# Reworked layout of the split high/low product operands: h taken straight from the transposed buffer, only beta·h transposed back, with new row buffers and semaphores

A Trainium2 kernel in raw Bass, reviewed for correctness before it was run.

## The reference

~~~python
import numpy as np
import jax
import jax.numpy as jnp
def _softmax(x, axis=-1):
    return jax.nn.softmax(x, axis=axis)
def _gelu(x):
    return jax.nn.gelu(x, approximate=True)
def _silu(x):
    return jax.nn.silu(x)
def _sigmoid(x):
    return jax.nn.sigmoid(x)
def _layernorm(x, axis=-1, eps=1e-05):
    m = jnp.mean(x, axis=axis, keepdims=True)
    v = jnp.var(x, axis=axis, keepdims=True)
    return (x - m) / jnp.sqrt(v + eps)
def _scatter_add(tgt, idx, src, axis=0):
    return tgt.at[idx].add(src)
def _segment_sum(src, seg, n):
    return jax.ops.segment_sum(src, seg, n)
kernel_name = 'mk_lm_tower_d1_tok_ids4096_r4_e9ab71'
def setup_inputs(seed: int=0):
    np.random.seed(seed)
    _w = jnp.asarray
    def _rec_inputs():
        import jax
        import jax.numpy as jnp
        _rk = jax.random.key(seed)
        x = jax.random.randint(jax.random.fold_in(_rk, 1), (16, 1024), 0, 1024, jnp.int32)
        return x
    x = _rec_inputs()
    def _L0_tok_setup():
        import jax, jax.numpy as jnp
        import numpy as np
        BLOCK_SIZE = 16
        VOCAB = 1024
        N_EMBD = 64
        N_EMBD2 = 64
        B, T = (32, 256)
        def _shifted_indices(idx):
            shifts = []
            cur = idx
            for _ in range(BLOCK_SIZE):
                shifts.append(cur)
                cur = jnp.roll(cur, 1, axis=1).at[:, 0].set(VOCAB)
            return jnp.stack(shifts, 0)
        key = jax.random.key(seed)
        k1, k2, k3, k4 = jax.random.split(key, 4)
        idx = jax.random.randint(k1, (B, T), 0, VOCAB)
        wte = jax.random.normal(k2, (VOCAB + 1, N_EMBD), jnp.float32) * 0.02
        fan1 = BLOCK_SIZE * N_EMBD
        w1 = jax.random.normal(k3, (fan1, N_EMBD2), jnp.float32) / np.sqrt(fan1).astype(np.float32)
        b1 = jnp.zeros((N_EMBD2,), jnp.float32)
        w2 = jax.random.normal(k4, (N_EMBD2, VOCAB), jnp.float32) / np.sqrt(N_EMBD2).astype(np.float32)
        b2 = jnp.zeros((VOCAB,), jnp.float32)
        return {'idx': idx, 'wte': wte, 'w1': w1, 'b1': b1, 'w2': w2, 'b2': b2}
    _L0_tok_all = _L0_tok_setup()
    _L0_tok_in = {k: v for k, v in _L0_tok_all.items() if k in ('wte', 'w1', 'b1', 'w2', 'b2')}
    del _L0_tok_all
    def _L0_attn_setup():
        import jax, jax.numpy as jnp
        import numpy as np
        import math
        FACTOR = 1
        key = jax.random.key(seed)
        x = jax.random.normal(key, (8, 128, 1024), dtype=jnp.float32)
        return {'x': x}
    _L0_attn_all = _L0_attn_setup()
    _L0_attn_in = {k: v for k, v in _L0_attn_all.items() if k in ()}
    del _L0_attn_all
    def _L0_ffn_setup():
        import jax, jax.numpy as jnp
        import numpy as np
        key = jax.random.key(seed)
        k = jax.random.split(key, 6)
        x = jax.random.normal(k[0], (4, 512, 1024), jnp.float32)
        W = jax.random.normal(k[1], (1024, 1024), jnp.float32) * 0.02
        bias = jax.random.normal(k[2], (1024,), jnp.float32) * 0.02
        A = jax.random.normal(k[3], (16, 16, 1024), jnp.float32) * 0.02
        Bf = jax.random.normal(k[4], (16, 1024, 16), jnp.float32) * 0.02
        coeffs = jax.random.uniform(k[5], (16,), jnp.float32)
        scales = jnp.full((16,), 0.5, jnp.float32)
        return {'x': x, 'W': W, 'bias': bias, 'A': A, 'Bf': Bf, 'coeffs': coeffs, 'scales': scales}
    _L0_ffn_all = _L0_ffn_setup()
    _L0_ffn_in = {k: v for k, v in _L0_ffn_all.items() if k in ('W', 'bias', 'A', 'Bf', 'coeffs', 'scales')}
    del _L0_ffn_all
    return {'x': x, 'L0_tok_wte': _L0_tok_in['wte'], 'L0_tok_w1': _L0_tok_in['w1'], 'L0_tok_b1': _L0_tok_in['b1'], 'L0_tok_w2': _L0_tok_in['w2'], 'L0_tok_b2': _L0_tok_in['b2'], 'L0_ffn_W': _L0_ffn_in['W'], 'L0_ffn_bias': _L0_ffn_in['bias'], 'L0_ffn_A': _L0_ffn_in['A'], 'L0_ffn_Bf': _L0_ffn_in['Bf'], 'L0_ffn_coeffs': _L0_ffn_in['coeffs'], 'L0_ffn_scales': _L0_ffn_in['scales']}
def reference(x, L0_tok_wte, L0_tok_w1, L0_tok_b1, L0_tok_w2, L0_tok_b2, L0_ffn_W, L0_ffn_bias, L0_ffn_A, L0_ffn_Bf, L0_ffn_coeffs, L0_ffn_scales):
    import jax
    import jax.numpy as jnp
    def _L0_tok_ref(idx, wte, w1, b1, w2, b2):
        import jax, jax.numpy as jnp
        import numpy as np
        BLOCK_SIZE = 16
        VOCAB = 1024
        N_EMBD = 64
        N_EMBD2 = 64
        B, T = (32, 256)
        def _shifted_indices(idx):
            shifts = []
            cur = idx
            for _ in range(BLOCK_SIZE):
                shifts.append(cur)
                cur = jnp.roll(cur, 1, axis=1).at[:, 0].set(VOCAB)
            return jnp.stack(shifts, 0)
        sh = _shifted_indices(idx)
        emb = wte[sh]
        bsz, t = idx.shape
        x = jnp.transpose(emb, (1, 2, 0, 3)).reshape(bsz, t, BLOCK_SIZE * N_EMBD)
        h = jnp.tanh(x @ w1 + b1)
        logits = h @ w2 + b2
        return logits
    def _L0_attn_ref(x):
        import jax, jax.numpy as jnp
        import numpy as np
        import math
        FACTOR = 1
        B, C, L = x.shape
        xh = x[:, None]
        f = jnp.fft.rfft(xh, axis=-1)
        corr = jnp.fft.irfft(f * jnp.conj(f), n=L, axis=-1)
        top_k = int(FACTOR * math.log(L))
        weights, delay = jax.lax.top_k(corr, top_k)
        tmp_corr = jax.nn.softmax(weights, axis=-1)
        init_index = jnp.arange(L)
        idx = (init_index[None, None, None, None, :] + delay[..., None]) % L
        pattern = jnp.take_along_axis(xh[:, :, :, None, :], idx, axis=-1)
        delays_agg = jnp.sum(pattern * tmp_corr[..., None], axis=-2)
        return delays_agg[:, 0]
    def _L0_ffn_ref(x, W, bias, A, Bf, coeffs, scales):
        import jax, jax.numpy as jnp
        import numpy as np
        out = jnp.einsum('bsd,od->bso', x, W) + bias
        xa = jnp.einsum('bsd,erd->ebsr', x, A)
        w = coeffs * scales
        upd = jnp.einsum('ebsr,eor,e->bso', xa, Bf, w)
        return out + upd
    h = _L0_tok_ref(x, L0_tok_wte, L0_tok_w1, L0_tok_b1, L0_tok_w2, L0_tok_b2)
    h = h + _L0_attn_ref(_layernorm(h, axis=-1))
    h = h + _L0_ffn_ref(_layernorm(h, axis=-1), L0_ffn_W, L0_ffn_bias, L0_ffn_A, L0_ffn_Bf, L0_ffn_coeffs, L0_ffn_scales)
    return h
_drawn_inputs = setup_inputs
def setup_inputs(seed=0):
    import zlib
    import numpy as np
    out = dict(_drawn_inputs(seed))
    spreads = {'L0_tok_b1': (0.0, 0.1), 'L0_tok_b2': (0.0, 0.1), 'L0_ffn_scales': (0.5, 0.2)}
    factors = {'L0_ffn_bias': 3.63}
    for name, (base, spread) in spreads.items():
        noise = np.random.default_rng([zlib.crc32(name.encode()), seed]).standard_normal(out[name].shape)
        drawn = base * np.exp(spread * noise) if base else spread * noise
        out[name] = jnp.asarray(drawn.astype(out[name].dtype))
    for name, factor in factors.items():
        out[name] = (out[name] * factor).astype(out[name].dtype)
    return out
~~~

## The kernel before

This version passed the check below.

Parts that the change does not touch are left out, as marked.

~~~python
import numpy as np
import concourse.bass as bass
from concourse import mybir
from concourse.alu_op_type import AluOpType as ALU
from contextlib import ExitStack
F32 = mybir.dt.float32
F32R = mybir.dt.float32r
I32 = mybir.dt.int32
U32 = mybir.dt.uint32
ACT = mybir.ActivationFunctionType
AX = mybir.AxisListType
P = 128
NSEQ, T, L = 16, 1024, 1024
E = 64
J = 16
VOCAB = 1024
NT = T // P
NE, R = 16, 16
ER = NE * R
KC = L // P
HALF = T // 2
EPS = 1e-5
GAP = 112.0
TOPK = 6
PAD = J
SPAN = PAD + T
XW = 32
NX = 8
def ge(eng, sem, count):
    if not isinstance(count, int) or count > 0:
        eng.wait_ge(sem, count)
# ... lines 32 to 35 left out
def tower_kernel(nc, ids, wte, w1, b1, w2, b2, wT, bias, aT, bfT, coeffs, scales,
                 ident, dft, idft, acf, lags, out, force_general=False):
    ctx = ExitStack()
    with ctx:
        def sb(name, shape, dt=F32):
            return ctx.enter_context(nc.sbuf_tensor(name, shape, dt))
        def ps(name, shape):
            return ctx.enter_context(nc.psum_tensor(name, shape, F32))
        def sem(name):
            return ctx.enter_context(nc.semaphore(name))
        xbar_twice = nc.dram_tensor("xbar_twice", (2 * L,), F32, kind="Internal").ap()
# ... lines 47 to 65 left out
        et_hl = [sb(f"et_hl{p}", [P, SPAN], F32R) for p in range(2)]
        et_hh = [sb(f"et_hh{p}", [P, SPAN + 8], F32R) for p in range(2)]
        hT = [sb(f"hT{p}", [P, T]) for p in range(2)]
        u_hi = [sb(f"u_hi{p}", [P, T], F32R) for p in range(2)]
        u_lo = [sb(f"u_lo{p}", [P, T], F32R) for p in range(2)]
        xT = [sb(f"xT{p}", [P, 2 * P], F32R) for p in range(2)]
        a_sb = [sb(f"a_sb{p}", [P, NT]) for p in range(2)]
        mean_sb = [sb(f"mean_sb{p}", [P, NT]) for p in range(2)]
        u_row = sb("u_row", [P, NT, 2 * E + 1])
        odd = sb("odd", [P, T + 1])
        x_row = sb("x_row", [P, NT, XW], F32R)
        prod = sb("prod", [P, NT, E + 1])
        var = sb("var", [P, NT])
        lin = sb("lin", [P, NT])
        cert = sb("cert", [P, NT])
# ... lines 81 to 102 left out
        w2cT = obuf[:, 0, 1, 0:KC * (E + 1)].rearrange("p (c n) -> p c n", c=KC)
        xa_sb = obuf[0:E + 1, 1, 0, 0:ER]
        xaT_sb = obuf[:, 1, 0, ER:ER + 2 * (E + 1)].rearrange("p (c n) -> p c n", c=2)
        g_hT = odd[:, 0:T]
        er_ld = obuf[:, 1, 0, 512:516]
        xbar_rows = xT[0][0:KC, 0:P]
        w2_hi, b_hi, b_lo = u_hi[1][0:E + 1, :], u_hi[1][E:E + 1, :], u_lo[1][E:E + 1, :]
        bias_hi, bias_lo = u_hi[1][0:1, :], u_lo[1][0:1, :]
        g_hi, g_lo = u_hi[1][96:97, :], u_lo[1][96:97, :]
        def hankel(c):
            tile = (P * c + 512) > L
            return extra[tile][:, P * c - 512 * tile:P * c - 512 * tile + 512]
        g_hT = odd[:, 0:T]
        er_ld = obuf[:, 1, 0, 512:516]
        o_ps = ps("o_ps", [P, 4, 512])
        conv_ps = ps("conv_ps", [P, 512])
        et_ps = ps("et_ps", [P, 512])
        sum_ps = ps("sum_ps", [P, 512])
        mix_ps = ps("mix_ps", [P, 512])
        def et_tiles(dst, odd_tiles):
            return dst[0:E, PAD:SPAN].rearrange("p (j two n) -> p j two n", two=2, n=P)[:, :, odd_tiles, :]
        def y_view(hh):
            return (mix_ps, sum_ps)[hh][:, 0:4 * (E + 3)].rearrange("p (i n) -> p i n", i=4)
        ids_in, pad_in, w1_in, b1_in, consts_in, w2_in, small_in, aT_in, bfT_in, hankel_in = (
            sem(n) for n in ("ids_in", "pad_in", "w1_in", "b1_in", "consts_in", "w2_in", "small_in", "aT_in", "bfT_in", "hankel_in"))
        wT_in = [sem(f"wT_in{n}") for n in range(KC // 2)]
        zeros_set = sem("zeros_set")
        pads_hi = sem("pads_hi")
        pads_set = sem("pads_set")
# ... lines 132 to 171 left out
        var_ready = sem("var_ready")
        cert_step = sem("cert_step")
        scal_step = sem("scal_step")
        u_ready = sem("u_ready")
        x_step = sem("x_step")
        x_ready = sem("x_ready")
        ut_done = sem("ut_done")
        hi_kept = sem("hi_kept")
        lo_kept = sem("lo_kept")
        xt_done = sem("xt_done")
        xt_kept = sem("xt_kept")
        o_done = sem("o_done")
        oa_kept = sem("oa_kept")
# ... lines 185 to 196 left out
        FIRST = 4
# ... lines 198 to 213 left out
        def _(sp):
            sp.dma_start(ids_sb[:, :], ids).then_inc(ids_in, 16)
            sp.dma_start(w2c[0:E, :], w2).then_inc(w2_in, 16)
            sp.dma_start(w2c[E:E + 1, :], b2).then_inc(w2_in, 16)
            sp.dma_start(ident_sb[:, :], ident).then_inc(consts_in, 16)
            sp.dma_start(b1_col[:, :], b1).then_inc(b1_in, 16)
            for half in range(2):
# ... lines 221 to 240 left out
            sp.wait_ge(extra_zeroed, 1)
            sp.wait_ge(w_set, 3)
            for n, row in ((0, b_hi), (1, b_lo), (5, bias_hi), (6, bias_lo), (7, bias_hi)):
                sp.dma_start(extra[0][n:n + 1, :].bitcast(F32), row.bitcast(F32)).then_inc(row0_in, 16)
            sp.wait_ge(w_set, 4)
            for n, row in ((2, g_hi), (3, g_lo), (4, g_hi)):
                sp.dma_start(extra[0][n:n + 1, :].bitcast(F32), row.bitcast(F32)).then_inc(row0_in, 16)
            sp.wait_ge(row0_in, 16 * NX)
            for i in range(1, 4):
                sp.dma_start(extra[i][XW * i:XW * i + NX, :].bitcast(F32), extra[0][0:NX, :].bitcast(F32)).then_inc(rows_in, 16)
            def step(g, u, front, mid, back):
                if back:
                    c = 2 * (g - 1) + u
# ... lines 254 to 273 left out
            with sp.If(need != 0):
                with sp.Fori(0, NSEQ * NT) as t:
                    for n, (src, used, count) in enumerate((
# ... lines 277 to 279 left out
                        dst, rows = (table[:, 0, :], src) if n == 2 else (table, src.rearrange("(c p) n -> p c n", p=P))
                        sp.dma_start(dst, rows).then_inc(g_table_in, 16)
                        wait_alone(sp, g_table_in, 96 * t + 16 * n + 16, sp_passed)
                    sp.wait_ge(g_dve, 10 * t + 10)
# ... lines 284 to 286 left out
        def _(pool):
# ... lines 288 to 298 left out
            for i in range(NT):
                gather_rows(0, i)
            pool.memset(x_row[:, :, :].bitcast(F32), 0.0)
            pool.memset(minus_half[:, :], -0.5)
            pool.memset(g_ones[:, :], 1.0)
            pool.memset(cert_max[:, :], -3.0e38)
            pool.memset(u_row[:, :, 2 * E:2 * E + 1], 1.0).then_inc(zeros_set, 1)
            pool.wait_ge(zeros_set, 1)
            pool.memset(x_row[:, :, 0:2].bitcast(F32), 1.0).then_inc(zeros_set, 1)
            def step(g, u, front, mid, back, last=False):
                a, b = 2 * g + u, 2 * g + u - 1
                more = front and not last
                if more:
# ... lines 312 to 319 left out
                if mid:
# ... lines 321 to 325 left out
                    wait_alone(pool, scal_step, 7 * b + 2, pool_passed)
                    pool.tensor_scalar(a_sb[pb][:, :], inv_std[:, :], 1.0, None, ALU.add).then_inc(scal_step, 1)
                    wait_alone(pool, scal_step, 7 * b + 3, pool_passed)
                    pool.tensor_tensor(a_sq[:, :], a_sb[pb][:, :], a_sb[pb][:, :], ALU.mult).then_inc(scal_step, 1)
                    wait_alone(pool, scal_step, 7 * b + 4, pool_passed)
                    pool.tensor_tensor(var2[:, :], a_sq[:, :], var[:, :], ALU.mult).then_inc(scal_step, 1)
                    wait_alone(pool, scal_step, 7 * b + 5, pool_passed)
                    pool.tensor_scalar(var2_eps[:, :], var2[:, :], EPS, None, ALU.add).then_inc(scal_step, 1)
                    wait_alone(pool, scal_step, 7 * b + 6, pool_passed)
                    pool.tensor_tensor(beta[:, :], var2_eps[:, :], minus_half[:, :], ALU.pow).then_inc(scal_step, 1)
                    if in_step(1, g, u):
                        pool.wait_ge(g_done, 1)
                    pool.wait_ge(h_ready, b + 1)
                    pool.tensor_copy(h_all[:, bass.ds(NT * E * b, NT * E)].rearrange("p (i e) -> p i e", i=NT),
                                     u_row[:, :, E:2 * E]).then_inc(h_saved, 1)
                if more:
                    for i in range(NT // 2, NT):
                        gather_rows(1 - u, i)
            for k in range(FIRST):
                step(k // 2, k % 2, True, k >= 1, k >= 2)
            with pool.Fori(FIRST // 2, NSEQ // 2 - 1) as g:
# ... lines 347 to 361 left out
        def _(act):
            act.wait_ge(b1_in, 16)
            nc.scalar.activation(hbar[0:E, :], b1_col[:, 0:1].to_broadcast([E, P]), ACT.Tanh).then_inc(hbar_set, 1)
            act.wait_ge(w2T_done, 1)
            for n, bank in enumerate((sum_ps, mix_ps)):
                nc.scalar.copy(w2cT[:, 4 * n:4 * n + 4, :],
                               bank[:, 0:4 * (E + 1)].rearrange("p (c n) -> p c n", c=4)).then_inc(w2T_kept, 1)
            act.wait_ge(w1_in, 32)
            nc.scalar.copy(shift_hi[:, :, :], w1_ld).then_inc(shift_hi_set, 1)
            def tile_out(c, pc, i):
                q = i // 2
                if i % 2 == 0:
                    ge(act, stored[q], 16 * c)
                act.wait_ge(o_done, NT * c + i + 1)
                nc.scalar.activation(obuf[:, q, i % 2, 0:512], o_ps[:, 2 * (i % 2), :], ACT.Identity,
                                     bias=mean_sb[pc][:, i:i + 1], scale=a_sb[pc][:, i:i + 1]).then_inc(oa_kept, 1)
            def step(g, u, front, mid, back):
                a, b, c = 2 * g + u, 2 * g + u - 1, 2 * (g - 1) + u
                pb = 1 - u
                def keep_et_hi():
                    act.wait_ge(et_done, a + 1)
                    for odd_tiles in range(2):
                        nc.scalar.copy(et_tiles(et_hl[u], odd_tiles), et_ps[E * odd_tiles:E * odd_tiles + E, :].rearrange(
                            "p (j n) -> p j n", n=P)).then_inc(et_hi_kept, 1)
                def keep_et_back():
                    act.wait_ge(et_hi_kept, 2 * a + 2)
                    nc.scalar.copy(et_hh[u][E:P, PAD + 8:PAD + 8 + T], et_hl[u][0:E, PAD:SPAN].bitcast(F32)).then_inc(et_back_kept, 1)
                def keep_odd(hh):
                    act.wait_ge(conv_done, 2 * a + hh + 1)
                    ge(act, shifts_added, 2 * a + hh)
                    n = HALF - hh
                    nc.scalar.copy(odd[0:E, HALF * hh + 1:HALF * hh + 1 + n], conv_ps[E:P, 0:n]).then_inc(odd_kept, 1)
                def take_tanh(hh):
                    act.wait_ge(shifts_added, 2 * a + hh + 1)
                    cols = slice(HALF * hh, HALF * (hh + 1))
                    nc.scalar.activation(hT[u][0:E, cols], hT[u][0:E, cols], ACT.Tanh,
                                         bias=b1_col[:, 0:1]).then_inc(tanh_done, 1)
                if back:
                    tile_out(c, u, 0)
                if mid:
                    act.wait_ge(h_done, b + 1)
                    ge(act, h_saved, b)
                    nc.scalar.copy(u_row[:, :, E:2 * E],
                                   sum_ps[:, :].rearrange("p (i e) -> p i e", i=NT)).then_inc(h_ready, 1)
                if front:
                    keep_et_hi()
                if back:
                    tile_out(c, u, 1)
                if front:
                    keep_et_back()
                if in_step(0, g, u):
                    act.wait_ge(pad_conv_done, 1)
                    nc.scalar.copy(odd[0:E, 0:1], conv_ps[E:P, 0:1]).then_inc(pad_conv_kept, 1)
                if back:
                    tile_out(c, u, 2)
                    tile_out(c, u, 3)
                if in_step(1, g, u):
                    act.wait_ge(g_done, 1)
                    nc.scalar.copy(g_hi, o_ps[E:E + 1, 0:2, :].rearrange("p a n -> p (a n)")).then_inc(g_hi_set, 1)
                if front:
                    keep_odd(0)
                if back:
                    tile_out(c, u, 4)
                if front:
                    take_tanh(0)
                if back:
                    tile_out(c, u, 5)
                if back and not front:
                    tile_out(c, u, 6)
                if mid:
                    for hh, bank in enumerate((sum_ps, mix_ps)):
                        act.wait_ge(ut_done, 2 * b + hh + 1)
                        nc.scalar.copy(u_hi[pb][:, HALF * hh:HALF * (hh + 1)], bank[:, :]).then_inc(hi_kept, 1)
                    act.wait_ge(xt_done, b + 1)
                    nc.scalar.copy(xT[pb][:, :], et_ps[:, 0:2 * P]).then_inc(xt_kept, 1)
                if front:
                    keep_odd(1)
                if front:
                    take_tanh(1)
# ... lines 441 to 444 left out
            steps(act, step, lambda: None, lambda: None)
            act.wait_ge(flag_set, 1)
            need = act.value_load(flag[0:1, 0:1], min_val=0, max_val=1)
            with act.If(need != 0):
                with act.Fori(0, NSEQ * NT) as t:
                    act.wait_ge(g_pe, 11 * t + 1)
                    nc.scalar.copy(g_hT[0:E + 1, 0:P], mix_ps[0:E + 1, 0:P]).then_inc(g_act, 1)
                    act.wait_ge(g_pe, 11 * t + 3)
                    nc.scalar.copy(hT[1][:, :], o_ps[:, 2:4, :].rearrange("p a n -> p (a n)")).then_inc(g_act, 1)
                    act.wait_ge(g_pe, 11 * t + 4)
                    spec = gathered[0][:, :, :].rearrange("p i n -> p (i n)")
                    nc.scalar.copy(spec, o_ps[:, 0:2, :].rearrange("p a n -> p (a n)"))
                    nc.scalar.activation(gathered[1][:, :, :].rearrange("p i n -> p (i n)"),
                                         o_ps[:, 0:2, :].rearrange("p a n -> p (a n)"), ACT.Square).then_inc(g_act, 1)
                    act.wait_ge(g_dve, 10 * t + 4)
                    nc.scalar.activation(g_row[:, 16:16 + TOPK], g_row[:, 8:8 + TOPK], ACT.Exp, bias=g_row[:, 3:4],
                                         accum_out=g_row[:, 2:3]).then_inc(g_act, 1)
                    act.wait_ge(g_pe, 11 * t + 6)
                    nc.scalar.copy(hT[1][:, :], o_ps[:, 2:4, :].rearrange("p a n -> p (a n)")).then_inc(g_act, 1)
                    act.wait_ge(g_pe, 11 * t + 7)
                    nc.scalar.copy(gathered[1][:, :, :].rearrange("p i n -> p (i n)"),
                                   o_ps[:, 0:2, :].rearrange("p a n -> p (a n)")).then_inc(g_act, 1)
                    act.wait_ge(g_pe, 11 * t + 9)
                    nc.scalar.copy(hT[1][:, :], o_ps[:, 2:4, :].rearrange("p a n -> p (a n)")).then_inc(g_act, 1)
        @block.vector
        def _(dve):
            for tile in (hbar, hT[0], hT[1]):
                nc.vector.memset(tile[E:E + 1, :], 1.0).then_inc(ones_set, 1)
            dve.wait_ge(w2_in, 32)
            nc.vector.reduce_sum(w2mean[:, :], w2c[:, :], AX.X).then_inc(w2_sum, 1)
            dve.wait_ge(w2_sum, 1)
            nc.vector.tensor_scalar(w2mean[:, :], w2mean[:, :], 1.0 / L, None, ALU.mult).then_inc(w2_mean, 1)
            dve.wait_ge(w2_mean, 1)
            nc.vector.tensor_scalar(w2c[:, :], w2c[:, :], w2mean[:, 0:1], None, ALU.subtract).then_inc(w2_centred, 1)
            dve.wait_ge(pad_in, 16)
            for p in range(2):
                nc.vector.tensor_copy(et_hh[p][0:E, 0:PAD], pad_col[:, 0:1].to_broadcast([E, PAD]))
                nc.vector.tensor_copy(et_hh[p][E:P, 0:PAD + 8], pad_col[:, 0:1].to_broadcast([E, PAD + 8]))
                nc.vector.tensor_copy(et_hl[p][0:E, 0:PAD], pad_col[:, 0:1].to_broadcast([E, PAD])).then_inc(pads_hi, 1)
            dve.wait_ge(pads_hi, 2)
            for p in range(2):
                nc.vector.tensor_tensor(et_hl[p][E:P, 0:PAD], pad_col[:, 0:1].to_broadcast([E, PAD]),
                                        et_hl[p][0:E, 0:PAD].bitcast(F32), ALU.subtract).then_inc(pads_set, 1)
            dve.wait_ge(shift_hi_set, 1)
            for half in range(2):
                rows, js = slice(E * half, E * half + E), slice(J // 2 * half, J // 2 * (half + 1))
                nc.vector.tensor_tensor(shift_lo[rows, :, :], w1_ld[rows, js, :], shift_hi[rows, js, :].bitcast(F32),
                                        ALU.subtract).then_inc(shift_set, 1)
            dve.wait_ge(mom_done, 1)
            nc.vector.tensor_copy(moments[:, E + 1:E + 2], w2mean[:, :])
# ... lines 495 to 514 left out
            def keep_xa():
                dve.wait_ge(small_in, 48)
                nc.vector.tensor_tensor(er_w[:, :], er_ld[:, 0:2], er_ld[:, 2:4], ALU.mult).then_inc(xa_kept, 1)
                dve.wait_ge(xa_done, 1)
                nc.vector.tensor_copy(xa_sb, sum_ps[0:E + 1, 0:ER]).then_inc(xa_kept, 1)
            def least_gap():
                dve.wait_ge(acf_done, 1)
                nc.vector.reduce_max(verdict[0:1, 1:2], o_ps[0:1, 2, :], AX.X).then_inc(acf_kept, 1)
                dve.wait_ge(acf_kept, 1)
                nc.vector.scalar_tensor_tensor(verdict[0:1, 2:3], o_ps[0:1, 3, 0:1], 1.0 - 1.0 / 512, verdict[0:1, 1:2],
                                               ALU.mult, ALU.subtract).then_inc(acf_kept, 1)
            def weight_halves():
                nc.vector.tensor_copy(w_hi[E:P, :], w2c[0:E, :])
                nc.vector.tensor_copy(w2_hi, w2c[:, :]).then_inc(w_hi_set, 1)
                dve.wait_ge(w_hi_set, 1)
                nc.vector.tensor_tensor(w_lo[E:P, :], w2c[0:E, :], w2_hi[0:E, :].bitcast(F32), ALU.subtract).then_inc(w_set, 1)
                nc.vector.tensor_tensor(b_lo, w2c[E:E + 1, :], b_hi.bitcast(F32), ALU.subtract).then_inc(w_set, 1)
                dve.wait_ge(w_set, 1)
                nc.vector.tensor_copy(bias_hi, bias_row[:, :]).then_inc(w_hi_set, 1)
                dve.wait_ge(w_hi_set, 2)
                nc.vector.tensor_tensor(bias_lo, bias_row[:, :], bias_hi.bitcast(F32), ALU.subtract).then_inc(w_set, 1)
            gw = o_ps[0:E, 0:2, :].rearrange("p a n -> p (a n)")
            gb = o_ps[E:E + 1, 0:2, :].rearrange("p a n -> p (a n)")
            def g_hi_halves():
                dve.wait_ge(g_done, 1)
                nc.vector.tensor_copy(w_hi[0:E, :], gw).then_inc(w_hi_set, 1)
                dve.wait_ge(g_hi_set, 1)
                nc.vector.tensor_tensor(g_lo, gb, g_hi.bitcast(F32), ALU.subtract).then_inc(w_set, 1)
            def g_lo_half():
                dve.wait_ge(w_hi_set, 3)
                nc.vector.tensor_tensor(w_lo[0:E, :], gw, w_hi[0:E, :].bitcast(F32), ALU.subtract).then_inc(w_set, 1)
            def give_verdict():
                dve.wait_ge(v_pool, 1)
                nc.vector.scalar_tensor_tensor(verdict[0:1, 5:6], verdict[0:1, 0:1], 4.0 * L, verdict[0:1, 4:5], ALU.mult,
                                               ALU.add).then_inc(v_dve, 1)
                dve.wait_ge(v_dve, 2)
                nc.vector.tensor_scalar(verdict[0:1, 6:7], verdict[0:1, 2:3], 0.98, -2 * GAP * EPS, ALU.mult,
# ... lines 552 to 557 left out
            def step(g, u, front, mid, back):
                a, b, c = 2 * g + u, 2 * g + u - 1, 2 * (g - 1) + u
                pb = 1 - u
                if not front and not mid:
                    dve.wait_ge(cert_step, 3 * NSEQ)
                    nc.vector.reduce_max(verdict[:, 3:4], cert_max[:, :], AX.X).then_inc(v_dve, 1)
                def keep_et_lo():
                    for odd_tiles in range(2):
                        dve.wait_ge(et_hi_kept, 2 * a + odd_tiles + 1)
                        lo = et_hl[u][E:P, PAD:SPAN].rearrange("p (j two n) -> p j two n", two=2, n=P)[:, :, odd_tiles, :]
                        nc.vector.tensor_tensor(lo, et_ps[E * odd_tiles:E * odd_tiles + E, :].rearrange("p (j n) -> p j n", n=P),
                                                et_tiles(et_hl[u], odd_tiles).bitcast(F32), ALU.subtract).then_inc(et_lo_kept, 1)
                def keep_et_top():
                    dve.wait_ge(et_hi_kept, 2 * a + 2)
                    nc.vector.tensor_copy(et_hh[u][0:E, PAD:SPAN], et_hl[u][0:E, PAD:SPAN].bitcast(F32)).then_inc(et_top_kept, 1)
                def add_shifts(hh):
                    dve.wait_ge(odd_kept, 2 * a + hh + 1)
                    cols = slice(HALF * hh, HALF * (hh + 1))
                    nc.vector.tensor_tensor(hT[u][0:E, cols], conv_ps[0:E, :], odd[0:E, cols], ALU.add).then_inc(shifts_added, 1)
                def variance(hh):
                    tiles = slice(4 * hh, 4 * hh + 4)
                    dve.wait_ge(h_ready, b + 1)
                    dve.wait_ge(y_done, 2 * b + hh + 1)
                    y = y_view(hh)
                    nc.vector.tensor_tensor(prod[:, tiles, :], y[:, :, 0:E + 1], u_row[:, tiles, E:2 * E + 1],
                                            ALU.mult).then_inc(prod_ready, 1)
                    nc.vector.tensor_copy(mean_sb[pb][:, tiles], y[:, :, E + 1])
                    nc.vector.tensor_copy(lin[:, tiles], y[:, :, E + 2])
                    dve.wait_ge(prod_ready, 2 * b + hh + 1)
                    nc.vector.tensor_reduce(var[:, tiles], prod[:, tiles, :], AX.X, ALU.add).then_inc(var_ready, 1)
                def scale_h():
                    dve.wait_ge(scal_step, 7 * b + 7)
                    nc.vector.tensor_tensor(u_row[:, :, 0:E], u_row[:, :, E:2 * E],
                                            beta[:, :].unsqueeze(2).to_broadcast([P, NT, E]), ALU.mult).then_inc(u_ready, 1)
                    nc.vector.reciprocal(inv_a[:, :], a_sb[pb][:, :]).then_inc(x_step, 1)
                    nc.vector.tensor_copy(x_row[:, :, 2:4], beta[:, :].unsqueeze(2).to_broadcast([P, NT, 2])).then_inc(x_step, 1)
                    dve.wait_ge(x_step, 3 * b + 1)
                    nc.vector.tensor_copy(x_row[:, :, 5:7], inv_a[:, :].unsqueeze(2).to_broadcast([P, NT, 2])).then_inc(x_step, 1)
                    dve.wait_ge(x_step, 3 * b + 2)
                    nc.vector.tensor_tensor(x_row[:, :, 4], beta[:, :], x_row[:, :, 2].bitcast(F32), ALU.subtract)
                    dve.wait_ge(x_step, 3 * b + 3)
                    nc.vector.tensor_tensor(x_row[:, :, 7], inv_a[:, :], x_row[:, :, 5].bitcast(F32),
                                            ALU.subtract).then_inc(x_ready, 1)
                if back:
                    tile_out(c, u, 0)
# ... lines 603 to 620 left out
                    nc.vector.tensor_scalar(cert[:, :], var[:, :], 2 * GAP + 4 * L, None, ALU.mult).then_inc(cert_step, 1)
                    dve.wait_ge(cert_step, 3 * b + 1)
                    nc.vector.scalar_tensor_tensor(cert[:, :], lin[:, :], -8.0 * L, cert[:, :], ALU.mult,
                                                   ALU.add).then_inc(cert_step, 1)
                    dve.wait_ge(cert_step, 3 * b + 2)
                    nc.vector.tensor_tensor(cert_max[:, :], cert_max[:, :], cert[:, :], ALU.max).then_inc(cert_step, 1)
                if in_step(1, g, u):
                    least_gap()
                    weight_halves()
                    scale_h()
                    g_hi_halves()
                if front:
                    add_shifts(0)
# ... lines 634 to 639 left out
                if mid and not in_step(1, g, u):
                    scale_h()
                if not front and not mid:
                    give_verdict()
                if back:
                    tile_out(c, u, 5)
                if back and not front:
                    tile_out(c, u, 6)
                if mid:
                    for hh, bank in enumerate((sum_ps, mix_ps)):
                        dve.wait_ge(hi_kept, 2 * b + hh + 1)
                        cols = slice(HALF * hh, HALF * (hh + 1))
                        nc.vector.tensor_tensor(u_lo[pb][:, cols], bank[:, :], u_hi[pb][:, cols].bitcast(F32),
                                                ALU.subtract).then_inc(lo_kept, 1)
                if in_step(0, g, u):
                    keep_xa()
                if front:
                    add_shifts(1)
                if back and front:
                    tile_out(c, u, 6)
# ... lines 660 to 666 left out
                                            None, ALU.mult).then_inc(xa_kept, 1)
            steps(dve, step, after_step0, lambda: None)
            dve.wait_ge(flag_set, 1)
            need = dve.value_load(flag[0:1, 0:1], min_val=0, max_val=1)
            with dve.If(need != 0):
                ab0, ab1 = hT[0][:, :], hT[1][:, :]
                rows = u_row[:, :, :].rearrange("p i n -> p (i n)")[:, 0:L]
                spec_x, spec_w = (gathered[n][:, :, :].rearrange("p i n -> p (i n)") for n in range(2))
                left, right = (o_ps[:, n:n + 2, :].rearrange("p a n -> p (a n)") for n in (0, 2))
                lag_row = obuf[:, 0, 0, :]
                LINKS = 26
                with dve.Fori(0, NSEQ * NT) as t:
                    count = [0]
# ... lines 680 to 689 left out
                    link(nc.vector.tensor_copy(prod[:, 0, 0:E], h_all[:, bass.ds(E * t, E)]))
                    nc.vector.memset(prod[:, 0, E:E + 1], 1.0).then_inc(g_dve, 1)
                    dve.wait_ge(g_pe, 11 * t + 2)
                    variance_eps(left, 0)
                    link(nc.vector.tensor_copy(g_row[:, 6:7], sum_ps[:, 0:1]))
                    link(nc.vector.tensor_scalar(rows, left, g_row[:, 6:7], None, ALU.add))
                    dve.wait_ge(g_pool, 2 * t + 1)
                    nc.vector.tensor_scalar(ab0, left, g_mv[:, 0:1], g_row[:, 1:2], ALU.subtract, ALU.mult).then_inc(g_dve, 1)
                    dve.wait_ge(g_pe, 11 * t + 5)
                    link(nc.vector.tensor_copy(ab0, right))
# ... lines 700 to 730 left out
                    dve.wait_ge(g_pool, 2 * t + 2)
                    nc.vector.tensor_scalar(ab0, rows, g_mv[:, 0:1], g_row[:, 5:6], ALU.subtract, ALU.mult).then_inc(g_dve, 1)
                    dve.wait_ge(g_pe, 11 * t + 10)
                    for n in range(2):
# ... lines 735 to 737 left out
                    dve.wait_ge(g_pe, 11 * t + 11)
                    nc.vector.tensor_tensor(g_hT[:, :], rows, left, ALU.add).then_inc(g_dve, 1)
                    dve.wait_ge(g_stored, 16 * t + 16)
                    assert count[0] == LINKS, count
        @block.tensor
        def _(pe):
# ... lines 744 to 775 left out
            def xbar_by_rows():
                pe.wait_ge(mom_kept, 4)
                tr(o_ps[0:KC, 0, 0:P], xbar_col[:, :], ident_sb[:, :]).then_inc(mom_done, 1)
            def xa_product():
                pe.wait_ge(aT_in, 16)
# ... lines 781 to 801 left out
                last.then_inc(acf_done, 1)
            def step(g, u, front, mid, back):
                a, b, c = 2 * g + u, 2 * g + u - 1, 2 * (g - 1) + u
                pb = 1 - u
                def tile_product(i):
                    if i == 0:
                        pe.wait_ge(hi_kept, 2 * c + 2)
                        pe.wait_ge(lo_kept, 2 * c + 2)
                        pe.wait_ge(xt_kept, c + 1)
                    if i == 1 and in_step(2, g, u):
                        pe.wait_ge(rows_in, 48)
                    ge(pe, oa_kept, NT * c + i - 1)
                    ge(pe, ov_kept, NT * c + i - 1)
                    cols = slice(P * i, P * (i + 1))
                    factors = ((u_hi[u][:, cols], w_hi), (u_lo[u][:, cols], w_hi), (u_hi[u][:, cols], w_lo),
# ... lines 817 to 822 left out
                def transpose_rows():
                    pe.wait_ge(rows_gathered[u], 16 * NT * (g + 1))
                    ge(pe, et_lo_kept, 2 * a)
                    ge(pe, xt_kept, a - 1)
                    for j in range(NT // 2):
                        last = tr(et_ps[:, P * j:P * (j + 1)],
                                  gathered[u][:, 2 * j:2 * j + 2, :].rearrange("p i e -> p (i e)"), ident_sb[:, :])
                    last.then_inc(et_done, 1)
                def transpose_h():
                    ge(pe, hi_kept, 2 * b - 1)
                    ge(pe, lo_kept, 2 * b - 1)
                    wait_alone(pe, tanh_done, 2 * b + 2, pe_passed)
                    for i in range(NT):
                        last = tr(sum_ps[:, E * i:E * (i + 1)], hT[pb][0:E, P * i:P * (i + 1)], ident_sb[0:E, 0:E])
                    last.then_inc(h_done, 1)
                def moments_of(hh):
                    if hh == 0 and in_step(1, g, u):
                        pe.wait_ge(xa_kept, 4)
                    elif hh == 0:
                        ge(pe, hi_kept, 2 * b)
                        ge(pe, lo_kept, 2 * b)
                    else:
                        pe.wait_ge(h_ready, b + 1)
                    y = y_view(hh)
                    for i in range(4):
                        col = HALF * hh + P * i
                        last = mm(y[:, i, :], hT[pb][0:E + 1, col:col + P], moments[:, :], start=True, stop=True)
                    last.then_inc(y_done, 1)
                def conv_half(hh):
                    if in_step(0, g, u):
                        pe.wait_ge(pad_conv_kept, 1)
                    if hh == 0:
                        pe.wait_ge(et_lo_kept, 2 * a + 2)
                        pe.wait_ge(et_top_kept, a + 1)
                        pe.wait_ge(et_back_kept, a + 1)
                    ge(pe, shifts_added, 2 * a + hh)
                    conv(u, PAD + HALF * hh, HALF).then_inc(conv_done, 1)
                if back:
                    tile_product(0)
# ... lines 862 to 888 left out
                    tile_product(4)
                    tile_product(5)
                if back and not front:
                    tile_product(6)
                if mid:
                    pe.wait_ge(u_ready, b + 1)
                    for hh, bank in enumerate((sum_ps, mix_ps)):
                        for i in range(4):
                            last = tr(bank[:, P * i:P * (i + 1)], u_row[:, 4 * hh + i, 0:2 * E], ident_sb[:, :])
                        last.then_inc(ut_done, 1)
                    pe.wait_ge(x_ready, b + 1)
                    ge(pe, et_lo_kept, 2 * (a + front))
                    for hh in range(2):
                        last = tr(et_ps[:, P * hh:P * (hh + 1)],
                                  x_row[:, 4 * hh:4 * hh + 4, :].bitcast(F32).rearrange("p i x -> p (i x)"), ident_sb[:, :])
                    last.then_inc(xt_done, 1)
                if front:
# ... lines 906 to 915 left out
            def after_step1():
                pe.wait_ge(w_set, 5)
                pe.wait_ge(acf_kept, 2)
                pe.wait_ge(row0_in, 16 * NX)
# ... lines 920 to 923 left out
            with pe.If(need != 0):
# ... lines 925 to 932 left out
                def spectrum():
# ... lines 934 to 937 left out
                    last.then_inc(g_pe, 1)
                def rows_from(dst, lhsT):
                    for n in range(2):
                        for c in range(KC):
# ... lines 942 to 944 left out
                with pe.Fori(0, NSEQ * NT) as t:
                    pe.wait_ge(g_dve, 10 * t + 1)
                    tr(mix_ps[0:E + 1, 0:P], prod[:, 0, :], ident_sb[:, :]).then_inc(g_pe, 1)
                    pe.wait_ge(g_act, 7 * t + 1)
                    for n in range(2):
                        mm(left[:, 512 * n:512 * (n + 1)], g_hT[0:E + 1, 0:P], w2c[:, 512 * n:512 * (n + 1)], start=True, stop=True)
                    mm(sum_ps[:, 0:1], g_hT[0:E + 1, 0:P], w2mean[:, :], start=True, stop=True).then_inc(g_pe, 1)
                    pe.wait_ge(g_dve, 10 * t + 3)
                    transpose_all()
# ... lines 954 to 985 left out
def kernel(**inputs):
# ... lines 987 to 999 left out
    arrays = {
# ... lines 1001 to 1011 left out
        "lags": np.tile(np.arange(L, dtype=np.float32), (P, 1)),
# ... lines 1013 to 1015 left out
    args = {n: nc.dram_tensor(f"in_{n}", v.shape, mybir.dt.from_np(v.dtype), kind="ExternalInput").ap()
            for n, v in arrays.items()}
    out = nc.dram_tensor("out", (NSEQ, T, L), F32, kind="ExternalOutput").ap()
# ... lines 1019 to 1022 left out
~~~

## The change

The stationary operand of the output product holds two 64-row halves, h and beta·h. The change copies the h half directly from `hT` into partitions 0:E. It sends only beta·h through the tensor engine, two token tiles per 128×128 transpose, so four transposes into one bank replace eight into two. The weight halves swap partitions to match. `u_row` becomes a flat `u_rows` split into `h_row` with its ones column and a contiguous `bh_row`, and `mix_ps` no longer takes part in the transposes.

~~~diff
--- before.py
+++ after.py
@@ -70,9 +70,11 @@
         u_lo = [sb(f"u_lo{p}", [P, T], F32R) for p in range(2)]
         xT = [sb(f"xT{p}", [P, 2 * P], F32R) for p in range(2)]
         a_sb = [sb(f"a_sb{p}", [P, NT]) for p in range(2)]
         mean_sb = [sb(f"mean_sb{p}", [P, NT]) for p in range(2)]
-        u_row = sb("u_row", [P, NT, 2 * E + 1])
+        u_rows = sb("u_rows", [P, NT * (2 * E + 1)])
+        h_row = u_rows[:, 0:NT * (E + 1)].rearrange("p (i n) -> p i n", i=NT)
+        bh_row = u_rows[:, NT * (E + 1):].rearrange("p (i e) -> p i e", i=NT)
         odd = sb("odd", [P, T + 1])
         x_row = sb("x_row", [P, NT, XW], F32R)
         prod = sb("prod", [P, NT, E + 1])
         var = sb("var", [P, NT])
@@ -105,9 +107,9 @@
         xaT_sb = obuf[:, 1, 0, ER:ER + 2 * (E + 1)].rearrange("p (c n) -> p c n", c=2)
         g_hT = odd[:, 0:T]
         er_ld = obuf[:, 1, 0, 512:516]
         xbar_rows = xT[0][0:KC, 0:P]
-        w2_hi, b_hi, b_lo = u_hi[1][0:E + 1, :], u_hi[1][E:E + 1, :], u_lo[1][E:E + 1, :]
+        b_hi, b_lo = u_hi[1][E:E + 1, :], u_lo[1][E:E + 1, :]
         bias_hi, bias_lo = u_hi[1][0:1, :], u_lo[1][0:1, :]
         g_hi, g_lo = u_hi[1][96:97, :], u_lo[1][96:97, :]
         def hankel(c):
             tile = (P * c + 512) > L
@@ -118,10 +120,12 @@
         conv_ps = ps("conv_ps", [P, 512])
         et_ps = ps("et_ps", [P, 512])
         sum_ps = ps("sum_ps", [P, 512])
         mix_ps = ps("mix_ps", [P, 512])
-        def et_tiles(dst, odd_tiles):
-            return dst[0:E, PAD:SPAN].rearrange("p (j two n) -> p j two n", two=2, n=P)[:, :, odd_tiles, :]
+        def tiles_of(seq, odd_tiles):
+            return seq.rearrange("p (j two n) -> p j two n", two=2, n=P)[:, :, odd_tiles, :]
+        def pair_bank(bank, odd_tiles):
+            return bank[E * odd_tiles:E * odd_tiles + E, :].rearrange("p (j n) -> p j n", n=P)
         def y_view(hh):
             return (mix_ps, sum_ps)[hh][:, 0:4 * (E + 3)].rearrange("p (i n) -> p i n", i=4)
         ids_in, pad_in, w1_in, b1_in, consts_in, w2_in, small_in, aT_in, bfT_in, hankel_in = (
             sem(n) for n in ("ids_in", "pad_in", "w1_in", "b1_in", "consts_in", "w2_in", "small_in", "aT_in", "bfT_in", "hankel_in"))
@@ -174,8 +178,10 @@
         scal_step = sem("scal_step")
         u_ready = sem("u_ready")
         x_step = sem("x_step")
         x_ready = sem("x_ready")
+        h_hi_kept = sem("h_hi_kept")
+        h_lo_kept = sem("h_lo_kept")
         ut_done = sem("ut_done")
         hi_kept = sem("hi_kept")
         lo_kept = sem("lo_kept")
         xt_done = sem("xt_done")
@@ -301,9 +307,9 @@
             pool.memset(x_row[:, :, :].bitcast(F32), 0.0)
             pool.memset(minus_half[:, :], -0.5)
             pool.memset(g_ones[:, :], 1.0)
             pool.memset(cert_max[:, :], -3.0e38)
-            pool.memset(u_row[:, :, 2 * E:2 * E + 1], 1.0).then_inc(zeros_set, 1)
+            pool.memset(h_row[:, :, E:E + 1], 1.0).then_inc(zeros_set, 1)
             pool.wait_ge(zeros_set, 1)
             pool.memset(x_row[:, :, 0:2].bitcast(F32), 1.0).then_inc(zeros_set, 1)
             def step(g, u, front, mid, back, last=False):
                 a, b = 2 * g + u, 2 * g + u - 1
@@ -336,9 +342,9 @@
                     if in_step(1, g, u):
                         pool.wait_ge(g_done, 1)
                     pool.wait_ge(h_ready, b + 1)
                     pool.tensor_copy(h_all[:, bass.ds(NT * E * b, NT * E)].rearrange("p (i e) -> p i e", i=NT),
-                                     u_row[:, :, E:2 * E]).then_inc(h_saved, 1)
+                                     h_row[:, :, 0:E]).then_inc(h_saved, 1)
                 if more:
                     for i in range(NT // 2, NT):
                         gather_rows(1 - u, i)
             for k in range(FIRST):
@@ -380,10 +386,10 @@
                 pb = 1 - u
                 def keep_et_hi():
                     act.wait_ge(et_done, a + 1)
                     for odd_tiles in range(2):
-                        nc.scalar.copy(et_tiles(et_hl[u], odd_tiles), et_ps[E * odd_tiles:E * odd_tiles + E, :].rearrange(
-                            "p (j n) -> p j n", n=P)).then_inc(et_hi_kept, 1)
+                        nc.scalar.copy(tiles_of(et_hl[u][0:E, PAD:SPAN], odd_tiles),
+                                       pair_bank(et_ps, odd_tiles)).then_inc(et_hi_kept, 1)
                 def keep_et_back():
                     act.wait_ge(et_hi_kept, 2 * a + 2)
                     nc.scalar.copy(et_hh[u][E:P, PAD + 8:PAD + 8 + T], et_hl[u][0:E, PAD:SPAN].bitcast(F32)).then_inc(et_back_kept, 1)
                 def keep_odd(hh):
@@ -400,9 +406,9 @@
                     tile_out(c, u, 0)
                 if mid:
                     act.wait_ge(h_done, b + 1)
                     ge(act, h_saved, b)
-                    nc.scalar.copy(u_row[:, :, E:2 * E],
+                    nc.scalar.copy(h_row[:, :, 0:E],
                                    sum_ps[:, :].rearrange("p (i e) -> p i e", i=NT)).then_inc(h_ready, 1)
                 if front:
                     keep_et_hi()
                 if back:
@@ -414,8 +420,11 @@
                     nc.scalar.copy(odd[0:E, 0:1], conv_ps[E:P, 0:1]).then_inc(pad_conv_kept, 1)
                 if back:
                     tile_out(c, u, 2)
                     tile_out(c, u, 3)
+                if mid:
+                    act.wait_ge(tanh_done, 2 * b + 2)
+                    nc.scalar.copy(u_hi[pb][0:E, :], hT[pb][0:E, :]).then_inc(h_hi_kept, 1)
                 if in_step(1, g, u):
                     act.wait_ge(g_done, 1)
                     nc.scalar.copy(g_hi, o_ps[E:E + 1, 0:2, :].rearrange("p a n -> p (a n)")).then_inc(g_hi_set, 1)
                 if front:
@@ -428,11 +437,11 @@
                     tile_out(c, u, 5)
                 if back and not front:
                     tile_out(c, u, 6)
                 if mid:
-                    for hh, bank in enumerate((sum_ps, mix_ps)):
-                        act.wait_ge(ut_done, 2 * b + hh + 1)
-                        nc.scalar.copy(u_hi[pb][:, HALF * hh:HALF * (hh + 1)], bank[:, :]).then_inc(hi_kept, 1)
+                    act.wait_ge(ut_done, b + 1)
+                    for odd_tiles in range(2):
+                        nc.scalar.copy(tiles_of(u_hi[pb][E:P, :], odd_tiles), pair_bank(sum_ps, odd_tiles)).then_inc(hi_kept, 1)
                     act.wait_ge(xt_done, b + 1)
                     nc.scalar.copy(xT[pb][:, :], et_ps[:, 0:2 * P]).then_inc(xt_kept, 1)
                 if front:
                     keep_odd(1)
@@ -523,27 +532,26 @@
                 dve.wait_ge(acf_kept, 1)
                 nc.vector.scalar_tensor_tensor(verdict[0:1, 2:3], o_ps[0:1, 3, 0:1], 1.0 - 1.0 / 512, verdict[0:1, 1:2],
                                                ALU.mult, ALU.subtract).then_inc(acf_kept, 1)
             def weight_halves():
-                nc.vector.tensor_copy(w_hi[E:P, :], w2c[0:E, :])
-                nc.vector.tensor_copy(w2_hi, w2c[:, :]).then_inc(w_hi_set, 1)
+                nc.vector.tensor_copy(b_hi, w2c[E:E + 1, :])
+                nc.vector.tensor_copy(w_hi[0:E, :], w2c[0:E, :]).then_inc(w_hi_set, 1)
                 dve.wait_ge(w_hi_set, 1)
-                nc.vector.tensor_tensor(w_lo[E:P, :], w2c[0:E, :], w2_hi[0:E, :].bitcast(F32), ALU.subtract).then_inc(w_set, 1)
+                nc.vector.tensor_tensor(w_lo[0:E, :], w2c[0:E, :], w_hi[0:E, :].bitcast(F32), ALU.subtract).then_inc(w_set, 1)
                 nc.vector.tensor_tensor(b_lo, w2c[E:E + 1, :], b_hi.bitcast(F32), ALU.subtract).then_inc(w_set, 1)
-                dve.wait_ge(w_set, 1)
                 nc.vector.tensor_copy(bias_hi, bias_row[:, :]).then_inc(w_hi_set, 1)
                 dve.wait_ge(w_hi_set, 2)
                 nc.vector.tensor_tensor(bias_lo, bias_row[:, :], bias_hi.bitcast(F32), ALU.subtract).then_inc(w_set, 1)
             gw = o_ps[0:E, 0:2, :].rearrange("p a n -> p (a n)")
             gb = o_ps[E:E + 1, 0:2, :].rearrange("p a n -> p (a n)")
             def g_hi_halves():
                 dve.wait_ge(g_done, 1)
-                nc.vector.tensor_copy(w_hi[0:E, :], gw).then_inc(w_hi_set, 1)
+                nc.vector.tensor_copy(w_hi[E:P, :], gw).then_inc(w_hi_set, 1)
                 dve.wait_ge(g_hi_set, 1)
                 nc.vector.tensor_tensor(g_lo, gb, g_hi.bitcast(F32), ALU.subtract).then_inc(w_set, 1)
             def g_lo_half():
                 dve.wait_ge(w_hi_set, 3)
-                nc.vector.tensor_tensor(w_lo[0:E, :], gw, w_hi[0:E, :].bitcast(F32), ALU.subtract).then_inc(w_set, 1)
+                nc.vector.tensor_tensor(w_lo[E:P, :], gw, w_hi[E:P, :].bitcast(F32), ALU.subtract).then_inc(w_set, 1)
             def give_verdict():
                 dve.wait_ge(v_pool, 1)
                 nc.vector.scalar_tensor_tensor(verdict[0:1, 5:6], verdict[0:1, 0:1], 4.0 * L, verdict[0:1, 4:5], ALU.mult,
                                                ALU.add).then_inc(v_dve, 1)
@@ -563,11 +571,10 @@
                     nc.vector.reduce_max(verdict[:, 3:4], cert_max[:, :], AX.X).then_inc(v_dve, 1)
                 def keep_et_lo():
                     for odd_tiles in range(2):
                         dve.wait_ge(et_hi_kept, 2 * a + odd_tiles + 1)
-                        lo = et_hl[u][E:P, PAD:SPAN].rearrange("p (j two n) -> p j two n", two=2, n=P)[:, :, odd_tiles, :]
-                        nc.vector.tensor_tensor(lo, et_ps[E * odd_tiles:E * odd_tiles + E, :].rearrange("p (j n) -> p j n", n=P),
-                                                et_tiles(et_hl[u], odd_tiles).bitcast(F32), ALU.subtract).then_inc(et_lo_kept, 1)
+                        hi, lo = (tiles_of(et_hl[u][r:r + E, PAD:SPAN], odd_tiles) for r in (0, E))
+                        nc.vector.tensor_tensor(lo, pair_bank(et_ps, odd_tiles), hi.bitcast(F32), ALU.subtract).then_inc(et_lo_kept, 1)
                 def keep_et_top():
                     dve.wait_ge(et_hi_kept, 2 * a + 2)
                     nc.vector.tensor_copy(et_hh[u][0:E, PAD:SPAN], et_hl[u][0:E, PAD:SPAN].bitcast(F32)).then_inc(et_top_kept, 1)
                 def add_shifts(hh):
@@ -578,17 +585,17 @@
                     tiles = slice(4 * hh, 4 * hh + 4)
                     dve.wait_ge(h_ready, b + 1)
                     dve.wait_ge(y_done, 2 * b + hh + 1)
                     y = y_view(hh)
-                    nc.vector.tensor_tensor(prod[:, tiles, :], y[:, :, 0:E + 1], u_row[:, tiles, E:2 * E + 1],
+                    nc.vector.tensor_tensor(prod[:, tiles, :], y[:, :, 0:E + 1], h_row[:, tiles, :],
                                             ALU.mult).then_inc(prod_ready, 1)
                     nc.vector.tensor_copy(mean_sb[pb][:, tiles], y[:, :, E + 1])
                     nc.vector.tensor_copy(lin[:, tiles], y[:, :, E + 2])
                     dve.wait_ge(prod_ready, 2 * b + hh + 1)
                     nc.vector.tensor_reduce(var[:, tiles], prod[:, tiles, :], AX.X, ALU.add).then_inc(var_ready, 1)
                 def scale_h():
                     dve.wait_ge(scal_step, 7 * b + 7)
-                    nc.vector.tensor_tensor(u_row[:, :, 0:E], u_row[:, :, E:2 * E],
+                    nc.vector.tensor_tensor(bh_row, h_row[:, :, 0:E],
                                             beta[:, :].unsqueeze(2).to_broadcast([P, NT, E]), ALU.mult).then_inc(u_ready, 1)
                     nc.vector.reciprocal(inv_a[:, :], a_sb[pb][:, :]).then_inc(x_step, 1)
                     nc.vector.tensor_copy(x_row[:, :, 2:4], beta[:, :].unsqueeze(2).to_broadcast([P, NT, 2])).then_inc(x_step, 1)
                     dve.wait_ge(x_step, 3 * b + 1)
@@ -623,8 +630,12 @@
                     nc.vector.scalar_tensor_tensor(cert[:, :], lin[:, :], -8.0 * L, cert[:, :], ALU.mult,
                                                    ALU.add).then_inc(cert_step, 1)
                     dve.wait_ge(cert_step, 3 * b + 2)
                     nc.vector.tensor_tensor(cert_max[:, :], cert_max[:, :], cert[:, :], ALU.max).then_inc(cert_step, 1)
+                if mid:
+                    dve.wait_ge(h_hi_kept, b + 1)
+                    nc.vector.tensor_tensor(u_lo[pb][0:E, :], hT[pb][0:E, :], u_hi[pb][0:E, :].bitcast(F32),
+                                            ALU.subtract).then_inc(h_lo_kept, 1)
                 if in_step(1, g, u):
                     least_gap()
                     weight_halves()
                     scale_h()
@@ -645,13 +656,12 @@
                     tile_out(c, u, 5)
                 if back and not front:
                     tile_out(c, u, 6)
                 if mid:
-                    for hh, bank in enumerate((sum_ps, mix_ps)):
-                        dve.wait_ge(hi_kept, 2 * b + hh + 1)
-                        cols = slice(HALF * hh, HALF * (hh + 1))
-                        nc.vector.tensor_tensor(u_lo[pb][:, cols], bank[:, :], u_hi[pb][:, cols].bitcast(F32),
-                                                ALU.subtract).then_inc(lo_kept, 1)
+                    for odd_tiles in range(2):
+                        dve.wait_ge(hi_kept, 2 * b + odd_tiles + 1)
+                        nc.vector.tensor_tensor(tiles_of(u_lo[pb][E:P, :], odd_tiles), pair_bank(sum_ps, odd_tiles),
+                                                tiles_of(u_hi[pb][E:P, :], odd_tiles).bitcast(F32), ALU.subtract).then_inc(lo_kept, 1)
                 if in_step(0, g, u):
                     keep_xa()
                 if front:
                     add_shifts(1)
@@ -669,9 +679,9 @@
             dve.wait_ge(flag_set, 1)
             need = dve.value_load(flag[0:1, 0:1], min_val=0, max_val=1)
             with dve.If(need != 0):
                 ab0, ab1 = hT[0][:, :], hT[1][:, :]
-                rows = u_row[:, :, :].rearrange("p i n -> p (i n)")[:, 0:L]
+                rows = u_rows[:, 0:L]
                 spec_x, spec_w = (gathered[n][:, :, :].rearrange("p i n -> p (i n)") for n in range(2))
                 left, right = (o_ps[:, n:n + 2, :].rearrange("p a n -> p (a n)") for n in (0, 2))
                 lag_row = obuf[:, 0, 0, :]
                 LINKS = 26
@@ -804,8 +814,10 @@
                 a, b, c = 2 * g + u, 2 * g + u - 1, 2 * (g - 1) + u
                 pb = 1 - u
                 def tile_product(i):
                     if i == 0:
+                        pe.wait_ge(h_hi_kept, c + 1)
+                        pe.wait_ge(h_lo_kept, c + 1)
                         pe.wait_ge(hi_kept, 2 * c + 2)
                         pe.wait_ge(lo_kept, 2 * c + 2)
                         pe.wait_ge(xt_kept, c + 1)
                     if i == 1 and in_step(2, g, u):
@@ -828,21 +840,18 @@
                         last = tr(et_ps[:, P * j:P * (j + 1)],
                                   gathered[u][:, 2 * j:2 * j + 2, :].rearrange("p i e -> p (i e)"), ident_sb[:, :])
                     last.then_inc(et_done, 1)
                 def transpose_h():
-                    ge(pe, hi_kept, 2 * b - 1)
-                    ge(pe, lo_kept, 2 * b - 1)
+                    ge(pe, hi_kept, 2 * b)
+                    ge(pe, lo_kept, 2 * b)
                     wait_alone(pe, tanh_done, 2 * b + 2, pe_passed)
                     for i in range(NT):
                         last = tr(sum_ps[:, E * i:E * (i + 1)], hT[pb][0:E, P * i:P * (i + 1)], ident_sb[0:E, 0:E])
                     last.then_inc(h_done, 1)
                 def moments_of(hh):
                     if hh == 0 and in_step(1, g, u):
                         pe.wait_ge(xa_kept, 4)
-                    elif hh == 0:
-                        ge(pe, hi_kept, 2 * b)
-                        ge(pe, lo_kept, 2 * b)
-                    else:
+                    elif hh == 1:
                         pe.wait_ge(h_ready, b + 1)
                     y = y_view(hh)
                     for i in range(4):
                         col = HALF * hh + P * i
@@ -891,12 +900,12 @@
                 if back and not front:
                     tile_product(6)
                 if mid:
                     pe.wait_ge(u_ready, b + 1)
-                    for hh, bank in enumerate((sum_ps, mix_ps)):
-                        for i in range(4):
-                            last = tr(bank[:, P * i:P * (i + 1)], u_row[:, 4 * hh + i, 0:2 * E], ident_sb[:, :])
-                        last.then_inc(ut_done, 1)
+                    for j in range(NT // 2):
+                        last = tr(sum_ps[:, P * j:P * (j + 1)], bh_row[:, 2 * j:2 * j + 2, :].rearrange("p i e -> p (i e)"),
+                                  ident_sb[:, :])
+                    last.then_inc(ut_done, 1)
                     pe.wait_ge(x_ready, b + 1)
                     ge(pe, et_lo_kept, 2 * (a + front))
                     for hh in range(2):
                         last = tr(et_ps[:, P * hh:P * (hh + 1)],
~~~

## The check

The check is the build for the chip, then a run in the instruction-level simulator with its race detector on. The run must end, and the outputs must be finite and agree with the reference within bounds. The ways it can end:

A. it passes
B. a data race: two accesses to the same memory (SBUF, PSUM or DRAM) that nothing orders, a PSUM bank conflict among them
C. a semaphore race: a wait that different increments can meet, or an increment or clear that is not ordered with a wait and can change what the wait sees
D. deadlock or hang: instructions wait on each other for ever, whether the build finds the cycle, the simulator stops, or the run times out
E. NaN or inf turns up in an output or on the way
F. wrong values: finite, but they differ from the reference by more than the check allows
G. a read of memory that was never written or still holds another tile's data, or an access out of bounds
H. the build refuses the kernel: no space, an operand or instruction that the hardware rules do not allow, or a check of the builder such as low-precision accumulation
I. the chip stops the program with an error

## The review, before the run

**Layout.** `u_rows` has 8·129 = 1032 columns. `h_row` takes 8·65 = 520 and `bh_row` the remaining 512 = 8·64. The ones column moves to `h_row[:, :, E:E+1]`, and `prod` is [P, 4, 65] on both sides. `rows = u_rows[:, 0:L]` still fits.

Transpose j puts tile 2j on partitions 0:64 and tile 2j+1 on 64:128 of block j. `pair_bank` and `tiles_of` read and write it back as tile 2j+odd, as the `et` path already does.

Operand rows 0:E are now h, against `w_hi[0:E]` = `w2c`. Rows E:P are beta·h, against `w_hi[E:P]` = `gw`. `w_lo` follows the same swap, and every F32R buffer that the change touches still has F32R writers.

**Early write of `u_hi[pb][0:E]`.** This place deserves the least trust, because the copy now runs well before `ut_done`.
- Against products of sequence b-2: when `back` holds, scalar has passed `tile_out(c, u, 3)`, so `o_done` ≥ 8(b-1)+4. PE runs in order, so all products of b-2 are finished. The only `mid` step without `back` is step 1, which has no earlier product.
- Against the staged rows in `u_hi[1]`: `bias_hi` is row 0 and SP reads it by DMA. The first overwrite is in step 2 (pb = 1), after an `o_done` from a product that follows `pe.wait_ge(row0_in, 16 * NX)`.
- `u_lo[pb][0:E]` follows through `dve.wait_ge(h_hi_kept, b + 1)`, so it inherits both orders.

**`hT[pb]`.** Scalar reads it after `tanh_done` 2b+2, its own increments from the previous step. Vector rewrites the buffer in the next step, after having waited for `h_hi_kept`. Tanh then waits for `shifts_added`.

**`sum_ps`.** `transpose_h` waits for `hi_kept` and `lo_kept` at 2b, exactly the total after b sequences. `moments_of(1)` still waits for `h_ready`. The `bh_row` transposes wait for `u_ready`, which follows both variance reads. While vector reads partitions 0:64, scalar may read 64:128 of the same bank. These are different quadrants, the pattern already used on `et_ps`.

**`mix_ps`.** The dropped waits protected reads that no longer exist. The remaining reads in `variance(0)` precede `u_ready`, which PE awaited in the previous step. Step 1 keeps `xa_kept` 4.

**`h_row` and `bh_row` reuse.** Scalar rewrites `h_row` after `h_done` and `h_saved`; PE had passed the previous `u_ready`. Vector rewrites `bh_row` after the previous `hi_kept`, hence after `ut_done`.

**Weight staging.** The removed `w_set` 1 wait guarded `w2_hi` row 0 against `bias_hi`. That overlap is gone with `w2_hi`. `b_hi` precedes the incrementing `w_hi` copy on the same in-order engine. Totals stay at `w_hi_set` 3 and `w_set` 5, and SP's waits at 3 and 4 keep their meaning.

**Counts.** Per sequence: `h_hi_kept` 1, `h_lo_kept` 1, `ut_done` 1, `hi_kept` 2, `lo_kept` 2. The waits c+1, c+1, b+1, 2c+2 and 2c+2 match, and each semaphore has one incrementing engine.

**Deadlock.** Vector now waits for scalar after `tile_out(c, u, 3)`. That needs product 3, which needs `ov_kept` for tiles 0 and 1. Vector's tile 1 lies in lines not shown, and the line budget puts it before the wait. `conv_half(1)`, which needs `add_shifts(0)`, must come after product 3 on PE; scalar's order, with `keep_odd(1)` after `xt_kept`, agrees. The stronger `transpose_h` wait adds nothing, since `tile_product(0)` of the same step already needs `hi_kept` 2c+2 = 2b.

**Operand rules.** Vector's two-SBUF inputs start at the same partition (`hT` and `u_hi` at 0, `w2c` and `w_hi` at 0, `w2c` and `b_hi` at 64). The other changed subtractions take one PSUM input.

**Residual risk.** An alias of `u_hi[0]` or `u_lo[0]` in the hidden lines, such as `bias_row`, would be overwritten earlier in step 1 than before. The visible setup views favour `obuf`, and the `g_done` wait before `h_all` suggests `wT` lives there.

Chances: A 82, B 6, C 1, D 4, E 1, F 3, G 1, H 2, I 0.
Forecast: A

## The result

The version passed the check.

## Why

The run ended with values within bounds and no race reported. No earlier try and no run with a part left out is shown, so the reasons below are read from the code.

**Early copy of h.** `nc.scalar.copy(u_hi[pb][0:E, :], hT[pb][0:E, :])` no longer waits for a transpose, so nothing local to it protects the old contents of `u_hi[pb]`. The order can be read from its place after `tile_out(c, u, 3)`.
- With c = b-1, that call waits for `o_done` of 8(b-1)+4. PE issues products in order, so the products of sequence b-2, the last readers of this buffer, are done.
- Step 1 has `mid` without `back`, but no output product precedes it.
- Moved ahead of scalar's last `tile_out` of sequence b-2, in the step before, the copy would have lost this proof and would have needed another.

**Staged rows in `u_hi[1]` and `u_lo[1]`.** `bias_hi` and `bias_lo` sit in row 0, inside the range that h now fills. The first h copy with pb = 1 is in step 2, behind an `o_done` from that step's products. PE issues those after `pe.wait_ge(row0_in, 16 * NX)`, so the row DMAs have landed.

**The low half.** Vector waits `dve.wait_ge(h_hi_kept, b + 1)` before it writes `u_lo[pb][0:E]`, which passes on scalar's order. PE reads both halves only after `pe.wait_ge(h_hi_kept, c + 1)` and `pe.wait_ge(h_lo_kept, c + 1)`. Without these two waits the new writes would still be ordered against `tile_product(0)` through its waits for `hi_kept` and `lo_kept`, whose increments come later on the same engines.

**`sum_ps` as the one bank for the beta·h transposes.** Both copies of a sequence now come out of one bank, so `transpose_h` must wait for all of them. `ge(pe, hi_kept, 2 * b)` and its `lo_kept` twin equal the total after b sequences. The old count, 2b-1, would not by itself have covered the second copy, although `tile_product(0)` at the head of the same step already waits for 2c+2 = 2b. While scalar reads partitions 64:128, vector may read 0:64; these are different quadrants.

**`mix_ps`.** The waits dropped from `moments_of(0)` guarded copies that the bank no longer feeds. Its remaining step reader, `variance(0)`, precedes `u_ready` on vector, and PE waited for that in the previous step. Step 1 keeps `pe.wait_ge(xa_kept, 4)`.

**Layout.** Transpose j takes tiles 2j and 2j+1 of `bh_row`, so tile 2j lands on partitions 0:64 and tile 2j+1 on 64:128. `pair_bank` and `tiles_of` undo exactly this. The operand has h in rows 0:E and beta·h in E:P. `w_hi` and `w_lo` both swap, with `w2c` in 0:E and `gw` in E:P. Swapping only one of them would have paired one weight's high half with the other weight's low half.

**Weight staging.** The removed `dve.wait_ge(w_set, 1)` kept `bias_hi` off row 0 of `w2_hi` until that row had been read. `w2_hi` is gone, and `b_hi` is row 64. The totals stay at 3 for `w_hi_set` and 5 for `w_set`.

**Not settled.** Freedom from deadlock rests partly on left-out lines that place vector's `tile_out` of tile 1 and PE's products 1 to 3; the finished run confirms the order without showing it. Whether the general path under `need != 0`, which reuses `u_rows[:, 0:L]`, was taken is not shown.

## On a chip

No chip run is shown. That scalar and vector may read different quadrants of `sum_ps` at the same time rests on the Trainium skill's PSUM page, which measured such pairs as clean on trn2. How the chip rounds the float32r copies that form the high halves, and whether the whole program meets the bounds there, rests on nothing shown.

## The review in hindsight

The forecast was right. The deciding step was the one the review trusted least: it asked who could still be reading `u_hi[pb]` when the copy moved ahead of `ut_done`. It answered with a number, "so `o_done` ≥ 8(b-1)+4", and then treated step 1 and the staged row 0 as separate cases. That closed, for the printed lines, a new reuse hazard that no added semaphore covers.

The counts for `sum_ps` and the reason the `w_set` wait could go were also tied to lines. The deadlock paragraph leans on an inference about left-out lines and says so.

One real gap: numerics were not argued. The review checked which rows meet which weights, but did not say that `u_lo[pb][0:E]` is the difference of `hT` and the rounded copy just written. That subtraction is what lets the high and low halves still stand for the same h.

## What to carry to other kernels

When a write into a reused operand buffer is moved earlier, look for the last reader of the old contents and find the wait that now proves it finished; a place in the engine's program behind an existing wait can carry that proof without any new semaphore. When two banks are merged into one, recount the waits that free the bank. When halves of a contraction trade places, check that both operands and both their high and low parts moved together. Before dropping a wait, name the overlap it guarded and show that the overlap is gone or that another wait orders it.
